# A change to a kernel

A Trainium2 kernel in raw Bass. Each change is traced through the code before it is run; then its result is given, and at the end why.

## The inputs

From the reference program:

~~~python
kernel_name = 'mk_adaln_ffn_d1_seqx_r4_cbbf86'
_drawn_inputs = setup_inputs
def setup_inputs(seed: int=0):
    np.random.seed(seed)
    _w = jnp.asarray
    def _rec_inputs():
        import jax
        import jax.numpy as jnp
        _rk = jax.random.key(seed)
        x = -7.109e-05 + 0.9999 * jax.random.normal(jax.random.fold_in(_rk, 1), (64, 64, 1024), jnp.float32)
        _lenS = 64 - jax.random.randint(jax.random.fold_in(_rk, 7), (64,), 0, max(1, 64 // 4) + 1, jnp.int32)
        _lenS2 = 64 - jax.random.randint(jax.random.fold_in(_rk, 8), (64,), 0, max(1, 64 // 4) + 1, jnp.int32)
        itok_B_0_15 = jax.random.randint(jax.random.fold_in(_rk, 11), (64,), 0, 16, jnp.int32)
        return (x, itok_B_0_15)
    x, itok_B_0_15 = _rec_inputs()
    def _L0_cond_setup():
        import jax, jax.numpy as jnp
        import numpy as np
        B, C, T = (64, 64, 1024)
        S, D = (16, 64)
        key = jax.random.key(seed)
        k1, k2, k3 = jax.random.split(key, 3)
        x = jax.random.normal(k1, (B, C, T), dtype=jnp.float32)
        condition = jax.random.randint(k2, (B,), 0, S, dtype=jnp.int64)
        bound = float(np.sqrt(6.0 / C))
        weights = jax.random.uniform(k3, (S, C, D), dtype=jnp.float32, minval=-bound, maxval=bound)
        return {'x': x, 'condition': condition, 'weights': weights}
    _L0_cond_all = _L0_cond_setup()
    _L0_cond_in = {k: v for k, v in _L0_cond_all.items() if k in ('weights',)}
    del _L0_cond_all
    def _L0_ffn_setup():
        import jax, jax.numpy as jnp
        import numpy as np
        NUM_EXPERTS = 4
        HIDDEN = 1024
        RANK = 8
        ALPHA = 8.0
        SCALE = ALPHA / RANK
        key = jax.random.key(seed)
        ks = jax.random.split(key, 6)
        B, T, H, E, R = (4, 1024, HIDDEN, NUM_EXPERTS, RANK)
        x = jax.random.normal(ks[0], (B, T, H), dtype=jnp.float32)
        W_up = jax.random.normal(ks[1], (H, H), dtype=jnp.float32) / np.sqrt(H)
        gate_w = jax.random.normal(ks[2], (E, H), dtype=jnp.float32) / np.sqrt(H)
        expert_bias = jnp.zeros((E,), dtype=jnp.float32)
        lora_A = jax.random.normal(ks[3], (E, R, H), dtype=jnp.float32) / np.sqrt(H)
        lora_B = jax.random.normal(ks[4], (E, H, R), dtype=jnp.float32) * 0.01
        return {'x': x, 'W_up': W_up, 'gate_w': gate_w, 'expert_bias': expert_bias, 'lora_A': lora_A, 'lora_B': lora_B}
    _L0_ffn_all = _L0_ffn_setup()
    _L0_ffn_in = {k: v for k, v in _L0_ffn_all.items() if k in ('W_up', 'gate_w', 'expert_bias', 'lora_A', 'lora_B')}
    del _L0_ffn_all
    return {'x': x, 'itok_B_0_15': itok_B_0_15, 'L0_cond_weights': _L0_cond_in['weights'], 'L0_ffn_W_up': _L0_ffn_in['W_up'], 'L0_ffn_gate_w': _L0_ffn_in['gate_w'], 'L0_ffn_expert_bias': _L0_ffn_in['expert_bias'], 'L0_ffn_lora_A': _L0_ffn_in['lora_A'], 'L0_ffn_lora_B': _L0_ffn_in['lora_B']}
def setup_inputs(seed=0):
    import zlib
    import numpy as np
    out = dict(_drawn_inputs(seed))
    spreads = {'L0_ffn_expert_bias': (0.0, 0.1)}
    factors = {}
    for name, (base, spread) in spreads.items():
        noise = np.random.default_rng([zlib.crc32(name.encode()), seed]).standard_normal(out[name].shape)
        drawn = base * np.exp(spread * noise) if base else spread * noise
        out[name] = jnp.asarray(drawn.astype(out[name].dtype))
    for name, factor in factors.items():
        out[name] = (out[name] * factor).astype(out[name].dtype)
    return out
~~~

## The kernel

This version passes the check below. Parts that the changes do not touch are left out, as marked.

~~~python
import concourse.bass as bass
from concourse import mybir
from contextlib import ExitStack
def adaln_ffn_kernel(
    nc: bass.Bass,
    x: bass.AP,
    cond_index: bass.AP,
    cond_weights: bass.AP,
    w_up: bass.AP,
    gate_w: bass.AP,
    expert_bias: bass.AP,
    lora_a: bass.AP,
    lora_b: bass.AP,
    out: bass.AP,
):
    fp32 = mybir.dt.float32
    fp32r = mybir.dt.float32r
    i32 = mybir.dt.int32
    ALU = mybir.AluOpType
    ACT = mybir.ActivationFunctionType
    AX = mybir.AxisListType
    B, C, T = x.shape
    S, _, D = cond_weights.shape
    O, _ = w_up.shape
    E, R, _ = lora_a.shape
    P = 128
    KC = T // P
    OC = O // P
    KH = KC // 2
    OH = OC // 2
    HALF = T // 2
    ER = E * R
    GC = E + ER
    BANK = 512
    QUARTER = BANK // 2
    BLOCKS = B // 4
    WARM_UP = 62
    ROUTE_STEPS = 7
    assert C == D and 2 * D == P and HALF == BANK and O == T and BLOCKS % 2 == 0
    x_pairs = x.rearrange("(n b) c t -> n (b c) t", b=2)
    cond_rows = cond_weights.rearrange("s c d -> c s d")
    out_pairs = out.rearrange("(n b) c t -> n (b c) t", b=2)
    OPS = ["a11", "a12", "a22", "s1", "s2", "s4", "s3"]
    ROUTED = ["a11", "a12", "s2", "s3"]
    WIDE = BANK + GC
    ctx = ExitStack()
    with ctx:
        def sb(name, shape, dt):
            return ctx.enter_context(nc.sbuf_tensor(name, shape, dt))
        def banks(name, n):
            return ctx.enter_context(nc.psum_tensor(name, [P, n, BANK], fp32))
        def sem(name):
            return ctx.enter_context(nc.semaphore(name))
        w_of, hl = {}, {}
        for op in ("a11", "a12", "s2", "s1", "s4"):
            w_of[op] = sb("w_" + op, [P, 2, KH, WIDE if op in ROUTED else BANK], fp32r)
        cond_hl = sb("cond_hl", [P, S, 2, D], fp32r)
        lora_b_hl = sb("lora_b_hl", [P, O], fp32r)
        ident = sb("ident", [P, P], fp32)
        plus = sb("plus", [P, P], fp32r)
        minus = sb("minus", [P, P], fp32r)
        rank_w = sb("rank_w", [P, E], fp32)
        bias_sb = sb("bias_sb", [P, GC], fp32)
        index_sb = sb("index_sb", [1, B], i32)
        x_sb = sb("x_sb", [P, 4, T], fp32)
        x_hl = sb("x_hl", [P, 2, 2, T], fp32r)
        y_small = sb("y_small", [P, BANK], fp32)
        a11 = sb("a11", [P, BANK], fp32)
        a12 = sb("a12", [P, BANK], fp32)
        a21 = sb("a21", [P, BANK], fp32)
        a22 = sb("a22", [P, BANK], fp32)
        s1_sum = sb("s1_sum", [P, BANK], fp32)
        s2_sum = sb("s2_sum", [P, BANK], fp32)
        for op in ("a11", "a12", "s2", "s1"):
            hl[op] = sb("hl_" + op, [P, 2, KH, P], fp32r)
        partial = sb("partial", [P, GC], fp32)
        scores = sb("scores", [P, GC], fp32)
# ... lines 78 to 84 left out
        w_raw = raw.enter_context(nc.sbuf_tensor("w_raw", [P, OC, T], fp32))
        cond_sb = raw.enter_context(nc.sbuf_tensor("cond_sb", [P, S, D], fp32))
        router_sb = raw.enter_context(nc.sbuf_tensor("router_sb", [GC, T], fp32))
        lora_b_sb = raw.enter_context(nc.sbuf_tensor("lora_b_sb", [P, E, OC, R], fp32))
        raw.enter_context(nc.sbuf_tensor("raw_rest", [P, KH * 2 * GC - OC * ER], fp32))
        lora_b4 = raw.enter_context(nc.sbuf_tensor("lora_b4", [P, OC, 4, ER], fp32))
        raw.close()
        w_of["s3"] = sb("w_s3", [P, 2, KH, WIDE], fp32r)
        w_of["a22"] = sb("w_a22", [P, 2, KH, BANK], fp32r)
        for op in ("s4", "s3", "a22"):
            hl[op] = sb("hl_" + op, [P, 2, KH, P], fp32r)
        bank_x = banks("bank_x", 2)
        bank_y = banks("bank_y", 2)
        bank_b = banks("bank_b", 1)
        bank_c = banks("bank_c", 1)
        y_ps = banks("y_ps", 2)
        chains = [bank_x, bank_y]
        ident_zero = sem("ident_zero")
        ident_done = sem("ident_done")
        signs_done = sem("signs_done")
        const_done = sem("const_done")
        bias_zero = sem("bias_zero")
        cond_loaded = sem("cond_loaded")
        index_loaded = sem("index_loaded")
        router_loaded = sem("router_loaded")
        bias_loaded = sem("bias_loaded")
        lora_b_loaded = sem("lora_b_loaded")
        lora_b_copied = sem("lora_b_copied")
        w_up_loaded = [sem(f"w_up_loaded{c}") for c in range(OC)]
        x_loaded = [sem(f"x_loaded{s}") for s in range(4)]
        stored = [sem(f"stored{t}") for t in range(2)]
        cond_high = sem("cond_high")
        cond_low = sem("cond_low")
        t1_added = sem("t1_added")
        t2_added = sem("t2_added")
        t4_added = sem("t4_added")
        turned = sem("turned")
        turned_high = sem("turned_high")
        turned_low = sem("turned_low")
        x_high = sem("x_high")
        x_low = sem("x_low")
        y_done = sem("y_done")
        y_small_out = sem("y_small_out")
        y_summed = sem("y_summed")
# ... lines 129 to 153 left out
        def in_blocks(eng, period):
            with eng.Fori(0, BLOCKS // 2 - 1) as group:
                for n in range(2):
                    period(group * 2 + (n + 1), (n + 1) % 2, False)
            period(BLOCKS - 1, (BLOCKS - 1) % 2, True)
        def is_last(q):
            return isinstance(q, int) and q == BLOCKS - 1
        def wide(ap):
            return ap.rearrange("q (a n) -> q a n", a=2)
        def x_part(par, t, half):
            return x_sb[:, 2 * par + t, half * BANK:(half + 1) * BANK]
        def halves_of(bank):
            return bank[:, :, :].rearrange("q n (g a d) -> q (n g) a d", a=2, d=D)
        FIRST_Y = [(y_ps, y_small), (bank_x, s1_sum), (bank_y, s2_sum), (y_ps, y_small)]
        S3_CUTS = list(range(0, KH * WIDE, BANK)) + [KH * WIDE]
        S3_PARTS = len(S3_CUTS) - 1
        bb, bc, y0, y1 = (bank_b, 0), (bank_c, 0), (y_ps, 0), (y_ps, 1)
        x0, x1, p0, p1 = (bank_x, 0), (bank_x, 1), (bank_y, 0), (bank_y, 1)
        TURNS = [("a11", 0, bc), ("a12", 0, bb), ("s4", 0, p0), ("a11", 1, bc), ("a12", 1, bb), ("s2", 0, y1),
                 ("s1", 0, bb), ("a11", 2, bc), ("s1", 1, bb), ("a11", 3, p1), ("s2", 1, p0), ("s4", 1, y1),
                 ("s4", 2, x1), ("a12", 2, bc), ("gate", 0, x0), ("s1", 2, bb), ("s4", 3, p0), ("lora", 0, y1),
                 ("a12", 3, p1), ("s2", 2, y0), ("s2", 3, bc), ("a22", 0, p0), ("a22", 1, y1), ("a22", 2, y0),
                 ("s1", 3, bc), ("a22", 3, p1), ("s3", 0, bb), ("s3", 1, y1), ("s3", 2, y0), ("s3", 3, y1),
                 ("s3", 4, bb), ("lora", 1, bc)]
        GROUPS = [(op, c) for op, c, _ in TURNS]
        BANK_OF = [bank for _, _, bank in TURNS]
        FREED_BY = []
# ... lines 181 to 183 left out
        LAST_OF = {op: 1 + max(g for g, (o, _) in enumerate(GROUPS) if o == op) for op, _ in GROUPS}
        AT = {name: g for g, name in enumerate(GROUPS)}
        def turn_bank(g):
            bank, n = BANK_OF[g]
            return bank[:, n, :]
# ... lines 189 to 191 left out
        def gate_target(op, part):
            return w_of[op][:, part, :, QUARTER:QUARTER + GC]
        def flat_part(op, part, r):
            return w_of[op][:, part, :, :].rearrange("q k n -> q (k n)")[:, S3_CUTS[r]:S3_CUTS[r + 1]]
        def lora_columns(ap, h):
            return ap.rearrange("q (p j) -> q j p", j=OC)[:, h * OH:(h + 1) * OH, :]
        LOW_ROWS = slice(2 * ER, 4 * ER)
        @block.sync
        def _(sp):
            sp.dma_start(x_sb[:, 0, :], x_pairs[0]).then_inc(x_loaded[0], 16)
            sp.dma_start(cond_sb[C:2 * C, :, :], cond_rows).then_inc(cond_loaded, 16)
            sp.dma_start(index_sb[:, :], cond_index.rearrange("(a n) -> a n", a=1)).then_inc(index_loaded, 16)
            sp.dma_start(x_sb[:, 1, :], x_pairs[1]).then_inc(x_loaded[1], 16)
            for n in range(OC):
                c = n // 2 + OH * (n % 2)
                sp.dma_start(w_raw[:, c, :], w_up[c * P:(c + 1) * P, :]).then_inc(w_up_loaded[c], 16)
            for s in range(2, 4):
                sp.dma_start(x_sb[:, s, :], x_pairs[s]).then_inc(x_loaded[s], 16)
            def store(q, par, t, half):
                sp.dma_start(out_pairs[2 * q + t, :, half * BANK:(half + 1) * BANK], x_part(par, t, half))\
                    .then_inc(stored[t], 16)
            def store_quarter(q, par, n):
                cols = slice(n * QUARTER, (n + 1) * QUARTER)
                sp.dma_start(out_pairs[2 * q + 1, :, cols], x_sb[:, 2 * par + 1, cols]).then_inc(stored[1], 16)
            def period(q, par, closing):
                sp.wait_ge(c11_out, q + 1)
                store(q, par, 0, 0)
                sp.wait_ge(c12_out, q + 1)
                store(q, par, 0, 1)
                if is_last(q):
                    sp.wait_ge(c21_out, q + 1)
                    store_quarter(q, par, 0)
                    sp.wait_ge(c22_out, q + 1)
                    store(q, par, 1, 1)
                    sp.wait_ge(last_out, 1)
                    store_quarter(q, par, 1)
                else:
                    sp.wait_ge(c21_out, q + 1)
                    store(q, par, 1, 0)
                    sp.wait_ge(c22_out, q + 1)
                    store(q, par, 1, 1)
            period(0, 0, False)
            in_blocks(sp, period)
            for t in range(2):
                sp.wait_ge(stored[t], 32 * BLOCKS + 16 * t)
        @block.gpsimd
        def _(pool):
            pool.memset(ident[:, :], 0.0).then_inc(ident_zero, 1)
            pool.memset(bias_sb[:, :], 0.0).then_inc(bias_zero, 1)
            pool.wait_ge(ident_zero, 1)
            pool.affine_select(out=ident[:, :], in_=ident[:, :], compare_op=ALU.not_equal, fill=1.0,
                               base=0, pattern=[[-1, P]], channel_multiplier=1).then_inc(ident_done, 1)
            for e in range(E):
                pool.memset(rank_w[:, e:e + 1], float(E - e)).then_inc(const_done, 1)
            pool.dma_start(router_sb[0:E, :], gate_w).then_inc(router_loaded, 16)
            pool.dma_start(router_sb[E:GC, :], lora_a.rearrange("e r t -> (e r) t")).then_inc(router_loaded, 16)
            pool.dma_start(lora_b_sb[:, :, :, :], lora_b.rearrange("e (p j) r -> p e j r", p=P))\
                .then_inc(lora_b_loaded, 16)
            pool.wait_ge(bias_zero, 1)
            pool.dma_start(bias_sb[:, 0:E], expert_bias.rearrange("(a n) -> a n", a=1).to_broadcast([P, E]))\
                .then_inc(bias_loaded, 16)
            pool.wait_ge(lora_b_loaded, 16)
            for n in range(4):
                pool.tensor_copy(lora_b4[:, :, n, :].rearrange("p j (e r) -> p j e r", e=E),
                                 lora_b_sb[:, :, :, :].rearrange("p e j r -> p j e r")).then_inc(lora_b_copied, 1)
            def add_s1(q):
                pool.wait_ge(y_summed, 4 * q + 4)
                pool.tensor_tensor(s1_sum[:, :], a21[:, :], a22[:, :], ALU.add).then_inc(s1_added, 1)
            def add_s2(q):
                pool.wait_ge(s1_added, q + 1)
                pool.tensor_tensor(s2_sum[:, :], s1_sum[:, :], a11[:, :], ALU.subtract).then_inc(s2_added, 1)
            def add_s3(q):
                pool.tensor_tensor(a21[:, :], a11[:, :], a21[:, :], ALU.subtract).then_inc(s3_added, 1)
            def add_s4(q):
                pool.wait_ge(s2_added, q + 1)
                pool.wait_ge(low["a12"], q + 1)
                pool.tensor_tensor(a12[:, :], a12[:, :], s2_sum[:, :], ALU.subtract).then_inc(s4_added, 1)
            def add_t1_t2(c):
                b11 = w_raw[:, c, 0:HALF]
                b12, b22 = w_raw[:, OH + c, 0:HALF], w_raw[:, OH + c, HALF:T]
                pool.wait_ge(w_up_loaded[OH + c], 16)
                pool.wait_ge(turned, AT["a11", c] + 1)
                pool.tensor_tensor(b11, b12, b11, ALU.subtract).then_inc(t1_added, 1)
                pool.wait_ge(t1_added, c + 1)
                pool.tensor_tensor(b12, b22, b11, ALU.subtract).then_inc(t2_added, 1)
            def add_t4(c):
                b21, t2 = w_raw[:, c, HALF:T], w_raw[:, OH + c, 0:HALF]
                pool.wait_ge(t2_added, c + 1)
                pool.wait_ge(turned, AT["a12", c] + 1)
                pool.tensor_tensor(b21, b21, t2, ALU.subtract).then_inc(t4_added, 1)
            for c in range(OH):
                add_t1_t2(c)
            for c in range(OH):
                add_t4(c)
            add_s1(0)
            add_s2(0)
            add_s3(0)
            add_s4(0)
            def period(q, par, closing):
                pool.wait_ge(low["s1"], q)
                add_s1(q)
                pool.wait_ge(low["s2"], q)
                add_s2(q)
                add_s4(q)
                add_s3(q)
            in_blocks(pool, period)
        @block.scalar
        def _(act):
            act.dma_start(cond_sb[0:C, :, :], cond_rows).then_inc(cond_loaded, 16)
            def load_x(q, par, t):
                act.wait_ge(stored[t], 32 * (q - 1))
                act.dma_start(x_sb[:, 2 * par + t, :], x_pairs[2 * q + t]).then_inc(x_loaded[2 * par + t], 16)
            def split_x(q, par, t, used, halves=(0, 1)):
                act.wait_ge(x_loaded[2 * par + t], 8 * (q - par) + 16)
                if used:
                    act.wait_ge(y_done, 4 * q - 2 + 2 * t)
                for b in halves:
                    rows = slice(b * C, (b + 1) * C)
                    act.activation(x_hl[rows, t, b, :], x_sb[rows, 2 * par + t, :], ACT.Copy).then_inc(x_high, 1)
            def move_small_y(q, t, h, bank=y_ps, to=y_small):
                act.wait_ge(y_done, 4 * q + 2 * t + h + 1)
                act.activation(to[:, :].rearrange("q (g d) -> q g d", d=D), halves_of(bank)[:, :, 1, :],
                               ACT.Copy).then_inc(y_small_out, 1)
            def round_operand(op, src, q, used):
                if used:
                    act.wait_ge(product_done[op], q)
                act.activation(hl[op][:, 0, :, :], src[:, :].rearrange("q (k n) -> q k n", n=P), ACT.Copy)\
                   .then_inc(high[op], 1)
            def round_a11(q, used):
                act.wait_ge(y_summed, 4 * q + 1)
                round_operand("a11", a11, q, used)
            def round_a12(q, used):
                act.wait_ge(y_summed, 4 * q + 2)
                round_operand("a12", a12, q, used)
            def round_a22(q, used):
                act.wait_ge(y_summed, 4 * q + 4)
                round_operand("a22", a22, q, used)
            def round_s1(q, used):
                act.wait_ge(s1_added, q + 1)
                round_operand("s1", s1_sum, q, used)
# ... lines 332 to 340 left out
            def split_turned(op, c):
                g = AT[op, c]
                bank = turn_bank(g)
                act.wait_ge(turned, g + 1)
                if op == "gate":
                    halves = bank[:, 0:KC * GC].rearrange("q (h k c) -> q h k c", h=2, c=GC)
                    act.activation(gate_target("a11", 0), halves[:, 0], ACT.Copy)
                    act.activation(gate_target("a12", 0), halves[:, 1], ACT.Copy)
                    act.activation(gate_target("s2", 0), halves[:, 1], ACT.Copy).then_inc(turned_high, 1)
                elif op == "lora":
                    src = bank.rearrange("q (j p) -> q j p", p=P)
                    act.activation(lora_columns(lora_b_hl[:, :], c), src, ACT.Copy).then_inc(turned_high, 1)
                elif op == "s3":
                    dst = flat_part("s3", 0, c)
                    act.activation(dst, bank[:, 0:dst.shape[-1]], ACT.Copy).then_inc(turned_high, 1)
                else:
                    act.activation(turn_target(op, c, 0), bank.rearrange("q (k n) -> q k n", n=P), ACT.Copy)\
                       .then_inc(turned_high, 1)
            def move_z(q, par, t, used):
                act.wait_ge(z_turned, 2 * q + t + 1)
                if used:
                    act.wait_ge(delta22 if t else delta12, q)
                src = chains[1 - par][:, 1, 0:P] if t else bank_c[:, 0, 0:P]
                act.activation(z_t[t][:, :], src, ACT.Copy).then_inc(z_ready, 1)
            split_x(0, 0, 0, False)
            act.wait_ge(cond_loaded, 32)
            act.activation(cond_hl[:, :, 0, :], cond_sb[:, :, :], ACT.Copy).then_inc(cond_high, 1)
            act.wait_ge(ident_done, 1)
            act.activation(plus[:, :], ident[:, :], ACT.Copy).then_inc(signs_done, 1)
            act.activation(minus[:, :], ident[:, :], ACT.Copy, scale=-1.0).then_inc(signs_done, 1)
            split_x(0, 0, 1, False)
            move_small_y(0, 0, 0, *FIRST_Y[0])
            split_turned("a11", 0)
            split_turned("a12", 0)
            split_turned("s4", 0)
            move_small_y(0, 0, 1, *FIRST_Y[1])
            split_turned("a11", 1)
            split_turned("a12", 1)
            move_small_y(0, 1, 0, *FIRST_Y[2])
            split_turned("s2", 0)
            split_turned("s1", 0)
            round_a12(0, False)
            split_turned("a11", 2)
            move_small_y(0, 1, 1, *FIRST_Y[3])
            round_a11(0, False)
            split_turned("s1", 1)
            split_turned("a11", 3)
            split_turned("s2", 1)
            split_turned("s4", 1)
            split_turned("s4", 2)
            split_turned("a12", 2)
            split_turned("gate", 0)
            split_turned("s1", 2)
            split_turned("s4", 3)
            split_turned("lora", 0)
            split_turned("a12", 3)
            split_x(1, 1, 0, True, [0])
            split_turned("s2", 2)
            split_turned("s2", 3)
            split_x(1, 1, 0, True, [1])
            split_turned("a22", 0)
            split_turned("a22", 1)
            split_turned("a22", 2)
# ... lines 404 to 406 left out
            split_turned("s3", 1)
            round_s2(0, False)
            round_s1(0, False)
            round_s3(0, False)
            round_s4(0, False)
            for r in range(2, S3_PARTS):
                split_turned("s3", r)
            split_x(1, 1, 1, True, [0])
            move_small_y(1, 0, 0)
            split_turned("lora", 1)
            round_a22(0, False)
            round_a11(1, True)
            split_x(1, 1, 1, True, [1])
            move_small_y(1, 0, 1)
            move_z(0, 0, 0, False)
            move_small_y(1, 1, 0)
            move_z(0, 0, 1, False)
            round_a12(1, True)
            move_small_y(1, 1, 1)
            round_a22(1, True)
            def period(q, par, closing):
                if not closing:
                    load_x(q + 1, 1 - par, 0)
                round_s1(q, True)
                round_s2(q, True)
                if not closing:
                    load_x(q + 1, 1 - par, 1)
                    split_x(q + 1, 1 - par, 0, True)
                round_s4(q, True)
                round_s3(q, True)
                if not closing:
                    split_x(q + 1, 1 - par, 1, True)
                move_z(q, par, 0, True)
                if not closing:
                    move_small_y(q + 1, 0, 0)
                    round_a11(q + 1, True)
                    move_small_y(q + 1, 0, 1)
                    round_a12(q + 1, True)
                    move_small_y(q + 1, 1, 0)
                move_z(q, par, 1, True)
                if not closing:
                    move_small_y(q + 1, 1, 1)
                    round_a22(q + 1, True)
            in_blocks(act, period)
        @block.tensor
        def _(pe):
            def load_index(q, t):
                return [pe.value_load(index_sb[0:1, bass.ds(4 * q + 2 * t + b, 1)], min_val=0, max_val=S - 1)
                        for b in range(2)]
            def make_y(q, t, h, index, bank=None):
                if h == 0:
                    pe.wait_ge(x_low, 4 * q + 2 * t + 2)
                if bank is None:
                    bank = y_ps
                    pe.wait_ge(y_summed, 4 * q + 2 * t + h)
                for k in range(h * KH, (h + 1) * KH):
                    for b in range(2):
                        at = (k % 2) * 2 * P + b * P
                        mm = pe.matmul(bank[:, k % KH // 2, at:at + P], x_hl[:, t, b, k * P:(k + 1) * P],
                                       cond_hl[:, index[b], :, :], start=True, stop=True)
                mm.then_inc(y_done, 1)
            def turn_weights(op, c):
                g = AT[op, c]
                if FREED_BY[g]:
                    pe.wait_ge(turned_low, FREED_BY[g])
                bank = turn_bank(g)
                if op == "gate":
                    pe.wait_ge(router_loaded, 32)
                    for k in range(KC):
                        mm = pe.transpose(bank[:, k * GC:(k + 1) * GC], router_sb[:, k * P:(k + 1) * P],
                                          ident[0:GC, 0:GC])
                elif op == "lora":
                    pe.wait_ge(lora_b_copied, 4)
                    for j in range(OH):
                        mm = pe.transpose(bank[:, j * P:(j + 1) * P],
                                          lora_b4[:, c * OH + j, :, :].rearrange("p n q -> p (n q)"), ident[:, :])
                elif op == "s3":
                    pe.wait_ge(signs_done, 2)
                    pe.wait_ge(turned_low, LAST_OF["s2"])
                    for source, sign in (("s2", plus), ("a11", minus)):
                        for part in range(2):
                            src = flat_part(source, part, c)
                            mm = pe.matmul(bank[:, 0:src.shape[-1]], sign[:, :], src,
                                           start=(source == "s2" and part == 0), stop=(source == "a11" and part == 1))
                else:
                    if op == "a11":
                        pe.wait_ge(w_up_loaded[c], 16)
                        src = w_raw[:, c, 0:HALF]
                    elif op == "a12":
                        pe.wait_ge(w_up_loaded[c], 16)
                        src = w_raw[:, c, HALF:T]
                    elif op == "s1":
                        pe.wait_ge(t1_added, c + 1)
                        src = w_raw[:, c, 0:HALF]
                    elif op == "a22":
                        pe.wait_ge(t4_added, OH)
                        src = w_raw[:, c, HALF:T]
                    elif op == "s2":
                        pe.wait_ge(t2_added, c + 1)
                        src = w_raw[:, OH + c, 0:HALF]
                    else:
                        pe.wait_ge(w_up_loaded[OH + c], 16)
                        src = w_raw[:, OH + c, HALF:T]
                    for k in range(KH):
                        mm = pe.transpose(bank[:, k * P:(k + 1) * P], src[:, k * P:(k + 1) * P], ident[:, :])
                mm.then_inc(turned, 1)
            def multiply(op, q, bank, fresh):
                pe.wait_ge(low[op], q + 1)
                w = w_of[op]
                if op in ROUTED:
                    pieces = [(bank[:, 0, 0:QUARTER + GC], slice(0, QUARTER + GC)),
                              (bank[:, 1, 0:QUARTER], slice(QUARTER + GC, WIDE))]
                elif op == "a22" and not fresh:
                    pieces = [(bank[:, 0, 0:QUARTER], slice(0, QUARTER)),
                              (bank[:, 1, 0:QUARTER], slice(QUARTER, BANK))]
                else:
                    pieces = [(bank[:, 0, :], slice(0, BANK))]
                for k in range(KH):
                    for a, b in ((0, 0), (0, 1), (1, 0)):
                        for dst, cols in pieces:
                            mm = pe.matmul(dst, hl[op][:, a, k, :], w[:, b, k, cols],
                                           start=(fresh and k == 0 and a + b == 0),
                                           stop=(k == KH - 1 and a == 1), skip_group_check=not fresh)
                mm.then_inc(product_done[op], 1)
            def add_delta(t, dst, src):
                return pe.matmul(dst, z_t[t][:, :], src, start=False, stop=True, skip_group_check=True)
            def add_delta_pair(t, bank):
                for n in range(2):
                    mm = add_delta(t, bank[:, n, 0:QUARTER], lora_b_hl[:, n * QUARTER:(n + 1) * QUARTER])
                return mm
            def turn_z(dst, q, t):
                pe.wait_ge(route_step, ROUTE_STEPS * (2 * q + t + 1))
                pe.transpose(dst, z_parts[:, :, :].rearrange("p n q -> p (n q)"), ident[:, :]).then_inc(z_turned, 1)
            def delta11_of(q, pair):
                pe.wait_ge(z_ready, 2 * q + 1)
                add_delta_pair(0, pair).then_inc(delta11, 1)
            def delta12_of(q):
                add_delta(0, bank_c[:, 0, :], lora_b_hl[:, BANK:O]).then_inc(delta12, 1)
# ... lines 545 to 547 left out
            def finish(q, chain):
                pe.wait_ge(u3_out, q + 1)
                pe.wait_ge(low["a22"], q + 1)
                for n in range(2):
# ... lines 552 to 558 left out
                    if n == 0:
                        pe.wait_ge(z_ready, 2 * q + 2)
                        add_delta(1, chain[:, 0, 0:QUARTER], lora_b_hl[:, cols]).then_inc(delta21, 1)
                        pe.wait_ge(p5_out, q + 1)
                        add_delta(1, bank_b[:, 0, :], lora_b_hl[:, BANK:O]).then_inc(delta22, 1)
                mm.then_inc(product_done["a22"], 1)
            def second_delta(q, chain):
                pe.wait_ge(z_ready, 2 * q + 2)
# ... lines 567 to 571 left out
                turn_z(pair[:, 1, 0:P], q, 1)
            pe.wait_ge(ident_done, 1)
            for _ in range(WARM_UP):
                pe.transpose(bank_x[:, 0, 0:P], ident[:, :], ident[:, :])
            pe.wait_ge(index_loaded, 16)
            index = [load_index(0, t) for t in range(2)]
            pe.wait_ge(cond_low, 1)
            make_y(0, 0, 0, index[0], FIRST_Y[0][0])
            turn_weights("a11", 0)
            turn_weights("a12", 0)
            turn_weights("s4", 0)
            make_y(0, 0, 1, index[0], FIRST_Y[1][0])
            turn_weights("a11", 1)
            turn_weights("a12", 1)
            pe.wait_ge(turned_low, AT["s4", 0] + 1)
            make_y(0, 1, 0, index[1], FIRST_Y[2][0])
            pe.wait_ge(y_summed, 1)
            turn_weights("s2", 0)
            turn_weights("s1", 0)
            turn_weights("a11", 2)
            pe.wait_ge(turned_low, AT["s2", 0] + 1)
            make_y(0, 1, 1, index[1], FIRST_Y[3][0])
            turn_weights("s1", 1)
            pe.wait_ge(y_summed, 3)
            turn_weights("a11", 3)
            turn_weights("s2", 1)
            pe.wait_ge(y_summed, 4)
            turn_weights("s4", 1)
            turn_weights("s4", 2)
            turn_weights("a12", 2)
            turn_weights("gate", 0)
            turn_weights("s1", 2)
            turn_weights("s4", 3)
            turn_weights("lora", 0)
            turn_weights("a12", 3)
            turn_weights("s2", 2)
            turn_weights("s2", 3)
            pe.wait_ge(turned_low, AT["gate", 0] + 1)
            multiply("a11", 0, bank_x, True)
            index[0] = load_index(1, 0)
# ... lines 612 to 615 left out
            for r in range(3):
                turn_weights("s3", r)
            pe.wait_ge(turned_low, AT["a22", 3] + 1)
            multiply("a12", 0, bank_y, True)
            index[1] = load_index(1, 1)
            for r in range(3, S3_PARTS):
                turn_weights("s3", r)
            pe.wait_ge(p1_out, 1)
            multiply("s2", 0, bank_x, False)
            pe.wait_ge(turned_low, AT["s3", 3] + 1)
            make_y(1, 0, 0, index[0])
            turn_weights("lora", 1)
            pe.wait_ge(turned_low, AT["s3", 4] + 1)
            multiply("s1", 0, bank_b, True)
            pe.wait_ge(u2_out, 1)
            multiply("s3", 0, bank_x, False)
            make_y(1, 0, 1, index[0])
            pe.wait_ge(turned_low, AT["lora", 1] + 1)
            turn_z(bank_c[:, 0, 0:P], 0, 0)
            last_product(0, bank_x)
            delta11_of(0, bank_y)
            make_y(1, 1, 0, index[1])
# ... lines 638 to 642 left out
            def period(q, par, closing):
                chain, pair = chains[par], chains[1 - par]
                pe.wait_ge(c11_out, q)
                multiply("a11", q, chain, True)
                index = [None, None]
                if not closing:
                    index[0] = load_index(q + 1, 0)
                pe.wait_ge(c21_out, q)
                multiply("a12", q, pair, True)
                pe.wait_ge(c12_out, q)
                if not closing:
                    multiply("a22", q, bank_c, True)
                pe.wait_ge(p1_out, q + 1)
                multiply("s2", q, chain, False)
                if not closing:
                    make_y(q + 1, 0, 0, index[0])
                    pe.wait_ge(p4_out, q)
                turn_z(bank_c[:, 0, 0:P], q, 0)
                pe.wait_ge(c22_out, q)
                multiply("s1", q, bank_b, True)
                delta11_of(q, pair)
                if not closing:
                    make_y(q + 1, 0, 1, index[0])
                pe.wait_ge(u2_out, q + 1)
                multiply("s3", q, chain, False)
                if not closing:
                    index[1] = load_index(q + 1, 1)
                    make_y(q + 1, 1, 0, index[1])
                multiply("s4", q, bank_c, True)
                delta12_of(q)
                turn_second_z(q, pair)
                if closing:
                    finish(q, chain)
                else:
                    make_y(q + 1, 1, 1, index[1])
                    pe.wait_ge(u3_out, q + 1)
                    second_delta(q, chain)
            in_blocks(pe, period)
        @block.vector
        def _(dve):
            def split_x(q, par, t, b):
                rows, other = slice(b * C, (b + 1) * C), slice((1 - b) * C, (2 - b) * C)
                dve.wait_ge(x_high, 4 * q + 2 * t + b + 1)
                dve.tensor_tensor(x_hl[other, t, b, :], x_sb[rows, 2 * par + t, :],
                                  x_hl[rows, t, b, :].bitcast(fp32), ALU.subtract).then_inc(x_low, 1)
            def sum_y(dst, q, t, h, bank=y_ps, small=y_small):
                dve.wait_ge(y_small_out, 4 * q + 2 * t + h + 1)
                dve.tensor_tensor(dst[:, :].rearrange("q (g d) -> q g d", d=D), halves_of(bank)[:, :, 0, :],
                                  small[:, :].rearrange("q (g d) -> q g d", d=D), ALU.add).then_inc(y_summed, 1)
            def low_operand(op, src, q):
                dve.wait_ge(high[op], q + 1)
                dve.tensor_tensor(hl[op][:, 1, :, :], src[:, :].rearrange("q (k n) -> q k n", n=P),
                                  hl[op][:, 0, :, :].bitcast(fp32), ALU.subtract).then_inc(low[op], 1)
            def split_turned(op, c):
                g = AT[op, c]
                bank = turn_bank(g)
                dve.wait_ge(turned_high, g + 1)
                if op == "gate":
                    halves = bank[:, 0:KC * GC].rearrange("q (h k c) -> q h k c", h=2, c=GC)
                    for to, half in (("a11", 0), ("a12", 1)):
                        dve.tensor_tensor(gate_target(to, 1), halves[:, half], gate_target(to, 0).bitcast(fp32),
                                          ALU.subtract)
                    dve.tensor_tensor(gate_target("s2", 1), halves[:, 1], gate_target("s2", 0).bitcast(fp32),
                                      ALU.subtract).then_inc(turned_low, 1)
                elif op == "lora":
                    src = bank.rearrange("q (j p) -> q j p", p=P)
                    dst = lora_columns(lora_b_hl[LOW_ROWS, :], c)
                    dve.tensor_tensor(dst, src[LOW_ROWS], dst.bitcast(fp32), ALU.subtract).then_inc(turned_low, 1)
                elif op == "s3":
                    dst = flat_part("s3", 1, c)
                    dve.tensor_tensor(dst, bank[:, 0:dst.shape[-1]], flat_part("s3", 0, c).bitcast(fp32),
                                      ALU.subtract).then_inc(turned_low, 1)
                else:
                    dve.tensor_tensor(turn_target(op, c, 1), bank.rearrange("q (k n) -> q k n", n=P),
                                      turn_target(op, c, 0).bitcast(fp32), ALU.subtract).then_inc(turned_low, 1)
            def score(bank, addend):
                dve.tensor_tensor(scores[:, :], bank[:, 0, QUARTER:QUARTER + GC], addend[:, :], ALU.add)\
# ... lines 720 to 743 left out
            def add_bank(bank, par, t, half):
                return dve.tensor_tensor(x_part(par, t, half), bank[:, 0, :], x_part(par, t, half), ALU.add)
# ... lines 746 to 778 left out
                    dve.wait_ge(p4_out, q)
                add_pair(chains[par], par, 1, 0).then_inc(c21_out, 1)
            def after_delta22(q, par):
                dve.wait_ge(delta22, q + 1)
                dve.wait_ge(u3_out, q + 1)
                add_bank(bank_b, par, 1, 1).then_inc(c22_out, 1)
            for b in range(2):
                split_x(0, 0, 0, b)
            dve.wait_ge(cond_high, 1)
            dve.tensor_tensor(cond_hl[:, :, 1, :], cond_sb[:, :, :], cond_hl[:, :, 0, :].bitcast(fp32),
                              ALU.subtract).then_inc(cond_low, 1)
            for b in range(2):
                split_x(0, 0, 1, b)
            split_turned("a11", 0)
            split_turned("a12", 0)
            split_turned("s4", 0)
            sum_y(a11, 0, 0, 0, *FIRST_Y[0])
            split_turned("a11", 1)
            split_turned("a12", 1)
            sum_y(a12, 0, 0, 1, *FIRST_Y[1])
            split_turned("s2", 0)
            sum_y(a21, 0, 1, 0, *FIRST_Y[2])
            split_turned("s1", 0)
            split_turned("a11", 2)
            sum_y(a22, 0, 1, 1, *FIRST_Y[3])
            low_operand("a11", a11, 0)
            split_turned("s1", 1)
            split_turned("a11", 3)
            split_turned("s2", 1)
            split_turned("s4", 1)
            split_turned("s4", 2)
            split_turned("a12", 2)
            split_turned("gate", 0)
# ... lines 812 to 843 left out
            low_operand("s4", a12, 0)
            dve.wait_ge(low["s4"], 1)
            sum_y(a12, 1, 0, 1)
            route(0, 1)
# ... lines 848 to 857 left out
            def period(q, par, closing):
                after_p1(q, par)
                low_operand("s1", s1_sum, q)
                low_operand("s2", s2_sum, q)
                after_p2(q, par)
                if not closing:
                    for b in range(2):
                        split_x(q + 1, 1 - par, 0, b)
                    after_p4(q, par)
                low_operand("s4", a12, q)
                low_operand("s3", a21, q)
                after_p6(q, par)
                if closing:
                    low_operand("a22", a22, q)
                else:
                    sum_y(a11, q + 1, 0, 0)
                    split_x(q + 1, 1 - par, 1, 0)
                    low_operand("a11", a11, q + 1)
                after_p5(q, par)
                after_delta11(q, par)
                if not closing:
                    sum_y(a12, q + 1, 0, 1)
                    split_x(q + 1, 1 - par, 1, 1)
                    low_operand("a12", a12, q + 1)
                after_p7(q, par)
                route(q, 1)
                if not closing:
                    sum_y(a21, q + 1, 1, 0)
                after_delta12(q, par)
                if not closing:
                    sum_y(a22, q + 1, 1, 1)
                    after_delta21(q, par)
                    after_delta22(q, par)
                    low_operand("a22", a22, q + 1)
# ... lines 892 to 901 left out
_INS = ['x', 'itok_B_0_15', 'L0_cond_weights', 'L0_ffn_W_up', 'L0_ffn_gate_w', 'L0_ffn_expert_bias',
        'L0_ffn_lora_A', 'L0_ffn_lora_B']
def kernel(**inputs):
# ... lines 905 to 910 left out
    for name in _INS:
        a = _np.ascontiguousarray(inputs[name])
        arrays[f"in_{name}_dram"] = a
        args.append(nc.dram_tensor(f"in_{name}_dram", a.shape, _mybir.dt.from_np(a.dtype), kind="ExternalInput").ap())
    args.append(nc.dram_tensor("out_dram", inputs['x'].shape, _mybir.dt.float32, kind="ExternalOutput").ap())
# ... lines 916 to 919 left out
~~~

## The check

Each version is built for the chip and then run in the instruction-level simulator with its race detector on. The run must end, and the outputs must be finite and agree with the reference within bounds. A version can fail by a data race, a semaphore race, a deadlock, NaN or inf, wrong values, a read of memory that it has not written, or a refusal by the build. The simulator fills memory that was never written with NaN and refuses most reads of bytes that still belong to an earlier tile.

## Change 1, to the kernel above

~~~diff
--- before.py
+++ after.py
@@ -63,6 +63,9 @@
         bias_sb = sb("bias_sb", [P, GC], fp32)
         index_sb = sb("index_sb", [1, B], i32)
         x_sb = sb("x_sb", [P, 4, T], fp32)
+        early = ExitStack()
+        x_first = early.enter_context(nc.sbuf_tensor("x_first", [C, 2, T], fp32))
+        early.close()
         x_hl = sb("x_hl", [P, 2, 2, T], fp32r)
         y_small = sb("y_small", [P, BANK], fp32)
         a11 = sb("a11", [P, BANK], fp32)
@@ -104,7 +107,8 @@
         signs_done = sem("signs_done")
         const_done = sem("const_done")
         bias_zero = sem("bias_zero")
-        cond_loaded = sem("cond_loaded")
+        cond_loaded = [sem(f"cond_loaded{h}") for h in range(2)]
+        first_loaded = [sem(f"first_loaded{t}") for t in range(2)]
         index_loaded = sem("index_loaded")
         router_loaded = sem("router_loaded")
         bias_loaded = sem("bias_loaded")
@@ -164,7 +168,9 @@
             return x_sb[:, 2 * par + t, half * BANK:(half + 1) * BANK]
         def halves_of(bank):
             return bank[:, :, :].rearrange("q n (g a d) -> q (n g) a d", a=2, d=D)
-        FIRST_Y = [(y_ps, y_small), (bank_x, s1_sum), (bank_y, s2_sum), (y_ps, y_small)]
+        FIRST_Y = [y_ps[:, 0, :], y_ps[:, 1, :], bank_x[:, 0, :], bank_x[:, 1, :]]
+        def first_rows(t):
+            return x_first[:, t, :]
         S3_CUTS = list(range(0, KH * WIDE, BANK)) + [KH * WIDE]
         S3_PARTS = len(S3_CUTS) - 1
         bb, bc, y0, y1 = (bank_b, 0), (bank_c, 0), (y_ps, 0), (y_ps, 1)
@@ -199,12 +205,14 @@
         @block.sync
         def _(sp):
             sp.dma_start(x_sb[:, 0, :], x_pairs[0]).then_inc(x_loaded[0], 16)
-            sp.dma_start(cond_sb[C:2 * C, :, :], cond_rows).then_inc(cond_loaded, 16)
             sp.dma_start(index_sb[:, :], cond_index.rearrange("(a n) -> a n", a=1)).then_inc(index_loaded, 16)
+            sp.dma_start(first_rows(0), x[1]).then_inc(first_loaded[0], 16)
             sp.dma_start(x_sb[:, 1, :], x_pairs[1]).then_inc(x_loaded[1], 16)
+            sp.dma_start(first_rows(1), x[3]).then_inc(first_loaded[1], 16)
             for n in range(OC):
                 c = n // 2 + OH * (n % 2)
                 sp.dma_start(w_raw[:, c, :], w_up[c * P:(c + 1) * P, :]).then_inc(w_up_loaded[c], 16)
+            sp.dma_start(cond_sb[C:2 * C, :, :], cond_rows).then_inc(cond_loaded[1], 16)
             for s in range(2, 4):
                 sp.dma_start(x_sb[:, s, :], x_pairs[s]).then_inc(x_loaded[s], 16)
             def store(q, par, t, half):
@@ -287,6 +295,9 @@
             add_s2(0)
             add_s3(0)
             add_s4(0)
+            pool.wait_ge(cond_high, 1)
+            pool.tensor_tensor(cond_hl[:, :, 1, :], cond_sb[:, :, :], cond_hl[:, :, 0, :].bitcast(fp32),
+                               ALU.subtract).then_inc(cond_low, 1)
             def period(q, par, closing):
                 pool.wait_ge(low["s1"], q)
                 add_s1(q)
@@ -297,7 +308,7 @@
             in_blocks(pool, period)
         @block.scalar
         def _(act):
-            act.dma_start(cond_sb[0:C, :, :], cond_rows).then_inc(cond_loaded, 16)
+            act.dma_start(cond_sb[0:C, :, :], cond_rows).then_inc(cond_loaded[0], 16)
             def load_x(q, par, t):
                 act.wait_ge(stored[t], 32 * (q - 1))
                 act.dma_start(x_sb[:, 2 * par + t, :], x_pairs[2 * q + t]).then_inc(x_loaded[2 * par + t], 16)
@@ -308,10 +319,13 @@
                 for b in halves:
                     rows = slice(b * C, (b + 1) * C)
                     act.activation(x_hl[rows, t, b, :], x_sb[rows, 2 * par + t, :], ACT.Copy).then_inc(x_high, 1)
-            def move_small_y(q, t, h, bank=y_ps, to=y_small):
+            def move_small_y(q, t, h):
                 act.wait_ge(y_done, 4 * q + 2 * t + h + 1)
-                act.activation(to[:, :].rearrange("q (g d) -> q g d", d=D), halves_of(bank)[:, :, 1, :],
+                act.activation(y_small[:, :].rearrange("q (g d) -> q g d", d=D), halves_of(y_ps)[:, :, 1, :],
                                ACT.Copy).then_inc(y_small_out, 1)
+            def move_first_y(n, to):
+                act.wait_ge(y_done, n + 1)
+                act.activation(to[:, :], FIRST_Y[n], ACT.Copy).then_inc(y_summed, 1)
             def round_operand(op, src, q, used):
                 if used:
                     act.wait_ge(product_done[op], q)
@@ -362,26 +376,22 @@
                     act.wait_ge(delta22 if t else delta12, q)
                 src = chains[1 - par][:, 1, 0:P] if t else bank_c[:, 0, 0:P]
                 act.activation(z_t[t][:, :], src, ACT.Copy).then_inc(z_ready, 1)
-            split_x(0, 0, 0, False)
-            act.wait_ge(cond_loaded, 32)
-            act.activation(cond_hl[:, :, 0, :], cond_sb[:, :, :], ACT.Copy).then_inc(cond_high, 1)
             act.wait_ge(ident_done, 1)
             act.activation(plus[:, :], ident[:, :], ACT.Copy).then_inc(signs_done, 1)
             act.activation(minus[:, :], ident[:, :], ACT.Copy, scale=-1.0).then_inc(signs_done, 1)
-            split_x(0, 0, 1, False)
-            move_small_y(0, 0, 0, *FIRST_Y[0])
+            move_first_y(0, a11)
+            move_first_y(1, a12)
+            move_first_y(2, a21)
+            move_first_y(3, a22)
             split_turned("a11", 0)
             split_turned("a12", 0)
             split_turned("s4", 0)
-            move_small_y(0, 0, 1, *FIRST_Y[1])
             split_turned("a11", 1)
             split_turned("a12", 1)
-            move_small_y(0, 1, 0, *FIRST_Y[2])
             split_turned("s2", 0)
             split_turned("s1", 0)
             round_a12(0, False)
             split_turned("a11", 2)
-            move_small_y(0, 1, 1, *FIRST_Y[3])
             round_a11(0, False)
             split_turned("s1", 1)
             split_turned("a11", 3)
@@ -394,6 +404,9 @@
             split_turned("s4", 3)
             split_turned("lora", 0)
             split_turned("a12", 3)
+            for h in range(2):
+                act.wait_ge(cond_loaded[h], 16)
+            act.activation(cond_hl[:, :, 0, :], cond_sb[:, :, :], ACT.Copy).then_inc(cond_high, 1)
             split_x(1, 1, 0, True, [0])
             split_turned("s2", 2)
             split_turned("s2", 3)
@@ -414,6 +427,7 @@
             split_x(1, 1, 1, True, [0])
             move_small_y(1, 0, 0)
             split_turned("lora", 1)
+            act.wait_ge(cond_low, 1)
             round_a22(0, False)
             round_a11(1, True)
             split_x(1, 1, 1, True, [1])
@@ -453,17 +467,26 @@
             def load_index(q, t):
                 return [pe.value_load(index_sb[0:1, bass.ds(4 * q + 2 * t + b, 1)], min_val=0, max_val=S - 1)
                         for b in range(2)]
-            def make_y(q, t, h, index, bank=None):
+            def make_y(q, t, h, index):
                 if h == 0:
-                    pe.wait_ge(x_low, 4 * q + 2 * t + 2)
-                if bank is None:
-                    bank = y_ps
-                    pe.wait_ge(y_summed, 4 * q + 2 * t + h)
+                    pe.wait_ge(x_low, 4 * q + 2 * t - 2)
+                pe.wait_ge(y_summed, 4 * q + 2 * t + h)
                 for k in range(h * KH, (h + 1) * KH):
                     for b in range(2):
                         at = (k % 2) * 2 * P + b * P
-                        mm = pe.matmul(bank[:, k % KH // 2, at:at + P], x_hl[:, t, b, k * P:(k + 1) * P],
+                        mm = pe.matmul(y_ps[:, k % KH // 2, at:at + P], x_hl[:, t, b, k * P:(k + 1) * P],
                                        cond_hl[:, index[b], :, :], start=True, stop=True)
+                mm.then_inc(y_done, 1)
+            def make_first_y(t, h, index):
+                pe.wait_ge(x_loaded[t], 16)
+                if h == 0:
+                    pe.wait_ge(first_loaded[t], 16)
+                for k in range(KH):
+                    for b in range(2):
+                        at, cols = k * P + b * D, slice((h * KH + k) * P, (h * KH + k + 1) * P)
+                        rows = first_rows(t)[:, cols] if b else x_sb[0:C, t, cols]
+                        mm = pe.matmul(FIRST_Y[2 * t + h][:, at:at + D], rows, cond_sb[0:C, index[b], :],
+                                       start=True, stop=True)
                 mm.then_inc(y_done, 1)
             def turn_weights(op, c):
                 g = AT[op, c]
@@ -575,28 +598,25 @@
                 pe.transpose(bank_x[:, 0, 0:P], ident[:, :], ident[:, :])
             pe.wait_ge(index_loaded, 16)
             index = [load_index(0, t) for t in range(2)]
-            pe.wait_ge(cond_low, 1)
-            make_y(0, 0, 0, index[0], FIRST_Y[0][0])
+            pe.wait_ge(cond_loaded[0], 16)
+            make_first_y(0, 0, index[0])
+            make_first_y(0, 1, index[0])
+            make_first_y(1, 0, index[1])
+            make_first_y(1, 1, index[1])
             turn_weights("a11", 0)
             turn_weights("a12", 0)
             turn_weights("s4", 0)
-            make_y(0, 0, 1, index[0], FIRST_Y[1][0])
             turn_weights("a11", 1)
             turn_weights("a12", 1)
-            pe.wait_ge(turned_low, AT["s4", 0] + 1)
-            make_y(0, 1, 0, index[1], FIRST_Y[2][0])
-            pe.wait_ge(y_summed, 1)
+            pe.wait_ge(y_summed, 2)
             turn_weights("s2", 0)
             turn_weights("s1", 0)
             turn_weights("a11", 2)
-            pe.wait_ge(turned_low, AT["s2", 0] + 1)
-            make_y(0, 1, 1, index[1], FIRST_Y[3][0])
             turn_weights("s1", 1)
-            pe.wait_ge(y_summed, 3)
             turn_weights("a11", 3)
             turn_weights("s2", 1)
+            turn_weights("s4", 1)
             pe.wait_ge(y_summed, 4)
-            turn_weights("s4", 1)
             turn_weights("s4", 2)
             turn_weights("a12", 2)
             turn_weights("gate", 0)
@@ -623,6 +643,7 @@
             pe.wait_ge(p1_out, 1)
             multiply("s2", 0, bank_x, False)
             pe.wait_ge(turned_low, AT["s3", 3] + 1)
+            pe.wait_ge(cond_low, 1)
             make_y(1, 0, 0, index[0])
             turn_weights("lora", 1)
             pe.wait_ge(turned_low, AT["s3", 4] + 1)
@@ -682,13 +703,13 @@
         def _(dve):
             def split_x(q, par, t, b):
                 rows, other = slice(b * C, (b + 1) * C), slice((1 - b) * C, (2 - b) * C)
-                dve.wait_ge(x_high, 4 * q + 2 * t + b + 1)
+                dve.wait_ge(x_high, 4 * q + 2 * t + b - 3)
                 dve.tensor_tensor(x_hl[other, t, b, :], x_sb[rows, 2 * par + t, :],
                                   x_hl[rows, t, b, :].bitcast(fp32), ALU.subtract).then_inc(x_low, 1)
-            def sum_y(dst, q, t, h, bank=y_ps, small=y_small):
-                dve.wait_ge(y_small_out, 4 * q + 2 * t + h + 1)
-                dve.tensor_tensor(dst[:, :].rearrange("q (g d) -> q g d", d=D), halves_of(bank)[:, :, 0, :],
-                                  small[:, :].rearrange("q (g d) -> q g d", d=D), ALU.add).then_inc(y_summed, 1)
+            def sum_y(dst, q, t, h):
+                dve.wait_ge(y_small_out, 4 * q + 2 * t + h - 3)
+                dve.tensor_tensor(dst[:, :].rearrange("q (g d) -> q g d", d=D), halves_of(y_ps)[:, :, 0, :],
+                                  y_small[:, :].rearrange("q (g d) -> q g d", d=D), ALU.add).then_inc(y_summed, 1)
             def low_operand(op, src, q):
                 dve.wait_ge(high[op], q + 1)
                 dve.tensor_tensor(hl[op][:, 1, :, :], src[:, :].rearrange("q (k n) -> q k n", n=P),
@@ -782,25 +803,14 @@
                 dve.wait_ge(delta22, q + 1)
                 dve.wait_ge(u3_out, q + 1)
                 add_bank(bank_b, par, 1, 1).then_inc(c22_out, 1)
-            for b in range(2):
-                split_x(0, 0, 0, b)
-            dve.wait_ge(cond_high, 1)
-            dve.tensor_tensor(cond_hl[:, :, 1, :], cond_sb[:, :, :], cond_hl[:, :, 0, :].bitcast(fp32),
-                              ALU.subtract).then_inc(cond_low, 1)
-            for b in range(2):
-                split_x(0, 0, 1, b)
             split_turned("a11", 0)
             split_turned("a12", 0)
             split_turned("s4", 0)
-            sum_y(a11, 0, 0, 0, *FIRST_Y[0])
             split_turned("a11", 1)
             split_turned("a12", 1)
-            sum_y(a12, 0, 0, 1, *FIRST_Y[1])
             split_turned("s2", 0)
-            sum_y(a21, 0, 1, 0, *FIRST_Y[2])
             split_turned("s1", 0)
             split_turned("a11", 2)
-            sum_y(a22, 0, 1, 1, *FIRST_Y[3])
             low_operand("a11", a11, 0)
             split_turned("s1", 1)
             split_turned("a11", 3)
~~~

### Trace

1. The hunks in order:
 - `x_first` [C, 2, T] fp32 is allocated and freed just before `x_hl`, so it aliases it.
 - `cond_loaded` becomes two semaphores, and two `first_loaded` semaphores are new.
 - `FIRST_Y` becomes four single banks: `y_ps` 0 and 1, `bank_x` 0 and 1.
 - SP loads `x[1]` and `x[3]` into `x_first`. The upper half of `cond_sb` now loads after the weights.
 - Pool gets the `cond_hl` low part, placed after `add_s4(0)`, with `cond_low`.
 - ACT gets `move_first_y` with `y_summed`. Block 0's `split_x` is dropped, `cond_high` moves behind `a12` 3, and `act.wait_ge(cond_low, 1)` is put before `round_a22(0, False)`.
 - PE gets `make_first_y` and reordered waits, plus a `cond_low` wait before `make_y(1, 0, 0)`.
 - DVE loses block 0's splits, the cond low part and the first sums. Its counts fall by 4.

2. Is the first product correct in shape and layout? `rows` is [64, 128], `cond_sb[0:C, index[b], :]` is [64, 64], and the output is [128, 64] at `k * P + b * D`. For k=3, b=1 it ends at 384+64+64=512, inside one bank. The old layout put block (2k+b) at column (2k+b)*64, which is the same place. For t=0 the rows are batches 0 (`x_sb`) and 1 (`x[1]`). For t=1 they are 2 and 3. Both operands are fp32 at partitions 0..63 of SBUF and the output is PSUM. Each matmul has `start=True, stop=True` and nothing accumulates, so clearing the bank's bits costs nothing. Legal and equal in value.

3. Are the bytes present first? PE waits for `index_loaded` 16, `cond_loaded[0]` 16, `x_loaded[t]` 16 and, at h=0, `first_loaded[t]` 16. The h=1 call follows on the same engine. Each semaphore has one DMA at that count. Closed by those waits.

4. Does `x_hl` overwrite `x_first` too soon? `x_first` takes 8192 bytes: plane 0 lies on `x_hl[0:64, 0, 0]`, plane 1 on `x_hl[0:64, 0, 1]`. ACT's `split_x(1, 1, 0, True, [0])` writes plane 0 after `move_first_y(3, a22)` has waited for `y_done` 4. DVE's b=1 split writes plane 1 after `x_high` >= 4+0+1-3=2, which ACT raises after that same wait. Both are after all four PE readers.

5. Do the shifted counts agree? `x_high`: q=1, t=0, b=0 waits for 1, the first increment. q=1, t=1, b=1 waits for 4. `x_low`: q=1, t=0 waits for 2, and t=1 for 4. `y_small_out`: q=1 starts at 1. For q=2 the `x_high` wait starts at 5, after block 1's four. For q=15 it starts at 57, after 14 blocks of four. `y_done` still receives four in block 0, so `move_small_y(1, 0, 0)` waits for 5 rightly.

6. Can `y_summed` be met by mixed increments from ACT and DVE? DVE's first `sum_y` waits for `y_small_out` 1, which ACT raises after its four `y_summed` increments. The fifth therefore follows the four, and no semaphore race arises.

7. Are the PSUM banks free at the turns? `s2` 0 uses y1 and comes after `y_summed` 2, which covers `FIRST_Y[1]`. `s4` 1 reuses y1 behind `s2` 0, by FREED_BY, whose computation is left out. `s4` 2 takes x1 after `y_summed` 4, and `gate` takes x0 after the same wait. `s2` 2 in y0 is later still. The printed turn order equals `TURNS`. The y waits cover the four first banks.

8. Who reads `cond_sb` now, and when? ACT reads it for the high part, behind both `cond_loaded` waits. Then Pool reads it: `pool.wait_ge(cond_high, 1)` followed by `cond_sb[:, :, :]`, after `add_s4(0)`. `cond_sb` is inside `raw`, closed before `w_s3` and others are allocated. Which later tensors share its bytes?

9. Offsets per partition from `w_raw`: `w_raw` 8*1024*4 = [0, 32768), `cond_sb` 16*64*4 = [32768, 36864), `router_sb` [36864, 40960), `lora_b_sb` 1024 bytes to 41984, `raw_rest` (288-256)*4=128 bytes to 42112, `lora_b4` [42112, 46208). Second set: `w_s3` 2*4*548*4=17536 = [0, 17536), `w_a22` 16384 to 33920, `hl_s4` 4096 = [33920, 38016), `hl_s3` to 42112, `hl_a22` [42112, 46208). Both sets meet at exactly 42112, the purpose of `raw_rest`, so the common base is confirmed. `cond_sb` thus lies under the last 1152 bytes of `w_a22` (part 1, k=3) and under `hl_s4`.

10. What orders Pool's read before writes to `hl_s4`? `round_s4(0, False)` on ACT writes the high plane [33920, 35968); its body is left out, but the printed `round_operand` writes `hl[op][:, 0, :, :]`. DVE's `low_operand("s4", a12, 0)` writes `hl["s4"][:, 1]` = [35968, 38016), overlapping `cond_sb` in [35968, 36864). It waits only for `high["s4"]` 1. ACT raises that in `round_s4(0, False)`, which stands before `split_turned("lora", 1)` and before `act.wait_ge(cond_low, 1)`. So the ACT wait comes too late.

11. Could another Pool semaphore give the order? The last Pool increments before the cond instruction are `s3_added` and `s4_added`, from instructions preceding it. They say nothing about its read. After it Pool raises only `cond_low` and, in `period(1, ...)`, `s1_added` for block 1. PE's `cond_low` wait precedes `make_y(1, 0, 0)`; the s4 rounding on ACT is fed by `a12`, and no printed wait ties it to that product. DVE has no printed wait on `cond_low`. For ACT's write in `round_s4(0, False)` the order is missing.

12. The same question for `w_a22`: DVE's low part of the a22 turns writes part 1. PE waits for `t4_added` 4, ACT for `turned`, DVE for `turned_high`. Pool's `add_t4` is far before the cond instruction. `turn_target` is left out, but all four turns must fill `w_a22`, so the tail over [32768, 33920) is written with no order against Pool's read. Before the change DVE itself did this read, and PE waited for `cond_low` before all the weight turns; the moved read lost that order.

13. Does anything stop the run earlier? Pool's `cond_high` wait needs ACT past `a12` 3, whose inputs need only Pool's t1 and t2 sums, issued earlier. `add_s4(0)` waits for `low["a12"]`, which ACT and DVE reach without `cond_low`. ACT's `cond_low` wait needs only Pool, and PE's likewise. No cycle is found. Three extra semaphores are small against the 256 on the core, of which some are reserved, and `x_first` adds no space.

14. Weighing: a read of `cond_sb` on Pool is unordered against DVE's low a22 writes and against ACT's write of `hl_s4`. Missing order holds on every schedule. Wrong `cond_hl` low values would be a consequence only when the writer wins, so they rank second. The forecast is a data race in SBUF, reported on `cond_sb` against `w_a22` or `hl_s4`.

Verdict before the run: it fails with a data race (chance of passing: 4 in 100).

### Result

The version failed with a data race.

~~~text
RaceCondition: Single-core race (core 0)
READ(cond_sb) without proper synchronization with prior op WRITE(w_a22) which is DVE instruction #27, but this READ is only synchronized with DVE instructions through #25.
Prior Instruction I-2060 : DVE TensorTensor wait:S[turned_high]>=23 out=[dt.float32r@w_a22_set+2176:[[4096, 128], [512, 4], [1, 128]]] in=[dt.float32@y_ps_set+512:[[1024, 128], [1, 512]], dt.float32@w_a22_set+128:[[4096, 128], [512, 4], [1, 128]]] op=AluOpType.subtract  update:S[turned_low]++1
Current Instruction I-222 :  PL TensorTensor wait:S[cond_high]>=1 out=[dt.float32r@cond_hl_set+64:[[2048, 128], [128, 16], [1, 64]]] in=[dt.float32@cond_sb_set:[[1024, 128], [1, 1024]], dt.float32@cond_hl_set:[[2048, 128], [128, 16], [1, 64]]] op=AluOpType.subtract  update:S[cond_low]++1
~~~

## Trying a fix

Steps 8 to 12 found it: Pool's I-222 reads `cond_sb` while DVE's I-2060, #27, `turned_high` >= 23, writes `w_a22` part 1 for c=1. Moving ACT's `cond_low` wait before that turn orders both this write and the later `hl_s4` writes.

~~~diff
--- before.py
+++ after.py
@@ -413,4 +413,5 @@
             split_x(1, 1, 0, True, [1])
             split_turned("a22", 0)
+            act.wait_ge(cond_low, 1)
             split_turned("a22", 1)
             split_turned("a22", 2)
@@ -428,5 +429,4 @@
             move_small_y(1, 0, 0)
             split_turned("lora", 1)
-            act.wait_ge(cond_low, 1)
             round_a22(0, False)
             round_a11(1, True)
~~~

DVE's c=1 write follows ACT's `turned_high` increment, now behind `cond_low`. The c=0 block ends before `cond_sb` and needs no wait. The new risk is a deadlock: Pool first needs `low["a12"]`, raised on a DVE line left out. Synchronization through #25 makes that instruction likely #25, ahead of #27, so no cycle is expected. A second hidden race remains possible, but passing is more likely. Chance of passing: 86 in 100.

The patched version passed the check.

The run confirms that the wait for `cond_low` before turn 1 clears the reported race without a deadlock; the patched version was not run on a chip. It cures the fault. Naming #25 as the `low["a12"]` instruction was a guess at left-out lines, and the pass does not prove it. ACT's later turns give up their overlap with Pool's subtraction. A DVE wait before its own turn 1 would also mend this pair.

## Why change 1 failed

The rule is the message's: a read must be ordered against every write to its bytes. The shared bytes are the code's, since `raw` is closed before `w_s3`, `w_a22` and the last `hl` tensors are allocated. Before the change, DVE did the subtraction itself, and PE waited for `cond_low` before all the weight turns.

A chip could be harmed too: the Trainium skill's overview calls unsynchronised access to the same memory by independent engines a real hazard, and here weights could be read as conditions (not run).

The trace in hindsight. The forecast was right. Step 12 decided it, on the byte map of step 9.

Step 13 is false where it says the path past `a12` 3 has "inputs need only Pool's t1 and t2 sums": PE also runs `turn_weights("lora", 0)` before it, which waits for `lora_b_copied` 4. Those copies are issued earlier on Pool, so no cycle follows.

Step 8 leaves a reader out: PE also reads `cond_sb[0:C, index[b], :]` in `make_first_y`. That read precedes every weight turn on PE, so it adds no fault. Step 11 is false where it says that Pool later raises only `cond_low` and `s1_added`: its `period` also raises `s2_added`, `s4_added` and `s3_added`. They belong to block 1 and later, so they order none of block 0's writes.

Step 7 leaned on the left-out FREED_BY, and steps 10 and 12 on the left-out bodies of `round_s4` and `turn_target`. The message settles the a22 target, +2176.

The race of step 10, against `hl_s4`, was not reported. The patched version closes it as well: ACT's wait now stands before `round_s4(0, False)`, and DVE's low part waits for the `high["s4"]` raised there.

To carry over. When a read of a staging tensor moves to another engine or later in the program, add up which tensors are allocated over its bytes after the stack closes, and find what orders each later write to those bytes after the new reader: a wait or an explicit drain, direct or through other engines.
